# GpSimd completion waits in the Q/K high/low split, and new slots for the next batch's layernorm transposes

A Trainium2 kernel in raw Bass, reviewed for correctness before it was run.

## The reference

~~~python
import numpy as np
import jax
import jax.numpy as jnp
def _softmax(x, axis=-1):
    return jax.nn.softmax(x, axis=axis)
def _gelu(x):
    return jax.nn.gelu(x, approximate=True)
def _silu(x):
    return jax.nn.silu(x)
def _sigmoid(x):
    return jax.nn.sigmoid(x)
def _layernorm(x, axis=-1, eps=1e-5):
    m = jnp.mean(x, axis=axis, keepdims=True)
    v = jnp.var(x, axis=axis, keepdims=True)
    return (x - m) / jnp.sqrt(v + eps)
def _scatter_add(tgt, idx, src, axis=0):
    return tgt.at[idx].add(src)
def _segment_sum(src, seg, n):
    return jax.ops.segment_sum(src, seg, n)
kernel_name = 'mk_adj_preln_d1_adj_512_c73bf2'
def setup_inputs(seed: int = 0):
    np.random.seed(seed)
    _w = jnp.asarray
    def _rec_inputs():
        import jax
        import jax.numpy as jnp
        _gk = jax.random.key(seed)
        x = -0.0002928 + 1 * jax.random.normal(jax.random.fold_in(_gk, 1), (16, 1024, 512), jnp.float32)
        _w = (1.0 + jnp.arange(1024, dtype=jnp.float32)) ** -0.5
        _w = _w / _w.mean()
        _pij = jnp.clip(0.0078125 * _w[:, None] * _w[None, :], 0.0, 1.0)
        _a = jax.random.uniform(jax.random.fold_in(_gk, 2), (1024, 1024)) < _pij
        _a = jnp.logical_or(_a, jnp.eye(1024, dtype=bool))
        _af = _a.astype(jnp.float32)
        adj = _af
        return x, adj
    x, adj = _rec_inputs()
    def _L0_gnn_setup():
        import jax, jax.numpy as jnp
        import numpy as np
        B, N, D = (4, 2048, 512)
        H, HD = (8, 64)
        key = jax.random.key(seed)
        ks = jax.random.split(key, 6)
        x = jax.random.normal(ks[0], (B, N, D), dtype=jnp.float32)
        adj = (jax.random.uniform(ks[1], (N, N)) < 0.1).astype(jnp.float32)
        adj = jnp.maximum(adj, jnp.eye(N, dtype=jnp.float32))
        s = 0.02
        Wq = jax.random.normal(ks[2], (D, H * HD), dtype=jnp.float32) * s
        Wk = jax.random.normal(ks[3], (D, H * HD), dtype=jnp.float32) * s
        Wv = jax.random.normal(ks[4], (D, H * HD), dtype=jnp.float32) * s
        bq = jnp.zeros((H * HD,), dtype=jnp.float32)
        bk = jnp.zeros((H * HD,), dtype=jnp.float32)
        bv = jnp.zeros((H * HD,), dtype=jnp.float32)
        return {'x': x, 'adj': adj, 'Wq': Wq, 'bq': bq, 'Wk': Wk, 'bk': bk, 'Wv': Wv, 'bv': bv}
    _L0_gnn_all = _L0_gnn_setup()
    _L0_gnn_in = {k: v for k, v in _L0_gnn_all.items() if k in ('Wq', 'bq', 'Wk', 'bk', 'Wv', 'bv', )}
    del _L0_gnn_all
    return {
        "x": x,
        "adj": adj,
        "L0_gnn_Wq": _L0_gnn_in["Wq"],
        "L0_gnn_bq": _L0_gnn_in["bq"],
        "L0_gnn_Wk": _L0_gnn_in["Wk"],
        "L0_gnn_bk": _L0_gnn_in["bk"],
        "L0_gnn_Wv": _L0_gnn_in["Wv"],
        "L0_gnn_bv": _L0_gnn_in["bv"],
    }
def reference(x, adj, L0_gnn_Wq, L0_gnn_bq, L0_gnn_Wk, L0_gnn_bk, L0_gnn_Wv, L0_gnn_bv):
    import jax
    import jax.numpy as jnp
    def _L0_gnn_ref(x, adj, Wq, bq, Wk, bk, Wv, bv):
        import jax, jax.numpy as jnp
        import numpy as np
        B, N, D = (4, 2048, 512)
        H, HD = (8, 64)
        b, n, _ = x.shape
        q = (x @ Wq + bq).reshape(b, n, H, HD)
        k = (x @ Wk + bk).reshape(b, n, H, HD)
        v = (x @ Wv + bv).reshape(b, n, H, HD)
        scores = jnp.einsum('bihd,bjhd->bhij', q, k) / jnp.sqrt(jnp.float32(HD))
        mask = jnp.where(adj == 0, jnp.float32(-1000000000.0), jnp.float32(0.0))
        scores = scores + mask[None, None, :, :]
        weights = jax.nn.softmax(scores, axis=-1)
        out = jnp.einsum('bhij,bjhd->bihd', weights, v)
        return out.reshape(b, n, H * HD)
    h = jnp.maximum(_layernorm(x, axis=-1), 0.0)
    x = x + _L0_gnn_ref(h, adj, L0_gnn_Wq, L0_gnn_bq, L0_gnn_Wk, L0_gnn_bk, L0_gnn_Wv, L0_gnn_bv)
    return x
_drawn_inputs = setup_inputs
def setup_inputs(seed=0):
    import zlib
    import numpy as np
    out = dict(_drawn_inputs(seed))
    spreads = {'L0_gnn_bq': (0.0, 0.8), 'L0_gnn_bk': (0.0, 0.8), 'L0_gnn_bv': (0.0, 0.1)}
    factors = {'L0_gnn_Wq': 7.476, 'L0_gnn_Wk': 6.99}
    for name, (base, spread) in spreads.items():
        noise = np.random.default_rng([zlib.crc32(name.encode()), seed]).standard_normal(out[name].shape)
        drawn = base * np.exp(spread * noise) if base else spread * noise
        out[name] = jnp.asarray(drawn.astype(out[name].dtype))
    for name, factor in factors.items():
        out[name] = (out[name] * factor).astype(out[name].dtype)
    return out
~~~

## The kernel before

This version failed with a data race:

~~~text
RaceCondition: Serialization hazard (Pool instruction with Q7 core 4 reading SBUF partitions 64-79 then Pool instruction with Q7 core 0 reading SBUF partitions 64-79): the earlier instruction is Pool instruction #60 and engine Pool is only synchronized with Pool instructions through #59 when the current instruction issues; two Q7 cores both reading, or both writing, the same 16 SBUF partitions at the same time can corrupt data and hang the Pool engine (seen on trn2 hardware). Make the Pool engine wait for the earlier instruction's completion before it issues the current one.
Earlier instruction:
I-454 :  PL TensorTensor wait:S[v_hi]>=8 out=[dt.float32r@vs_set+7232:[[8192, 128], [128, 8], [1, 64]]] in=[dt.float32@vb_set:[[512, 128], [1, 512]], dt.float32@vs_set+7168:[[8192, 128], [128, 8], [1, 64]]] op=AluOpType.subtract  update:S[v_ready]++1
Current instruction:
I-458 :  PL TensorCopy out=[dt.float32r@qB_set+132096:[[2048, 64], [1, 512]]] in=[dt.float32@proj_set+32768:[[512, 64], [1, 512]]]  update:S[qk_high]++1
~~~

~~~python
from contextlib import ExitStack
import numpy as np
import concourse.bass as bass
from concourse import mybir
F32 = mybir.dt.float32
F32R = mybir.dt.float32r
BF16 = mybir.dt.bfloat16
ALU = mybir.AluOpType
ACT = mybir.ActivationFunctionType
AX = mybir.AxisListType
P = 128
B, N, D, H = 16, 1024, 512, 8
HD = D // H
C = D // P
NB = N // P
PAIRS = H // 2
GROUPS = 2 * H
GB = NB // 2
UNITS = GROUPS * NB
SBLOCKS = H * NB
SCALE = float(HD) ** -0.5
EPS = 1e-5
MASKED = 1.0e9
HALF = N // 2
RING = 8
LEAD = 5
LAG = 2
QK_AT = {32 * p + s: (p, k) for p in range(PAIRS) for k, s in enumerate((5, 9, 13, 17))}
HT_SLOTS = (83, 86, 89, 93, 96, 99, 103, 107)
HT_AT = {s: t for t, s in enumerate(HT_SLOTS)}
STATS_AT = {s - 4: t for t, s in enumerate(HT_SLOTS)}
V_FROM = UNITS - 6
V_AT = {V_FROM + j: (1, j) for j in range(6)} | {0: (0, 6), 1: (0, 7)}
V_SPLIT_AT = {s + 1: v for s, v in V_AT.items() if s + 1 < UNITS} | {0: (0, 5)}
XLN = 3
XLN_USES = [len(range(r, NB, XLN)) for r in range(XLN)]
def some(n):
    return not (isinstance(n, int) and n <= 0)
def adj_preln_kernel(nc, x, adj, Wq, bq, Wk, bk, Wv, bv, out):
    with ExitStack() as ctx:
        def sb(name, shape, dt=F32):
            return ctx.enter_context(nc.sbuf_tensor(name, shape, dt))
        def sem(name):
            return ctx.enter_context(nc.semaphore(name))
        wqk_dram = nc.dram_tensor("wqk_split", [PAIRS, P, 2 * C * 2 * P], F32, kind="Internal").ap()
        probs = sb("probs", [P, RING, N])
        mask = sb("mask", [P, NB, N], BF16)
        hT = sb("hT", [P, 2, C, N], F32R)
        vs = sb("vs", [P, NB, H, 2 * HD], F32R)
        qA = sb("qA", [P, N], F32R)
        k1A = sb("k1A", [P, N], F32R)
        k2A = sb("k2A", [P, N], F32R)
        qB = sb("qB", [P, 2, N], F32R)
        k1B = sb("k1B", [P, 2, N], F32R)
        k2B = sb("k2B", [P, 2, N], F32R)
        wv = sb("wv", [P, 2, C, D], F32R)
        wqk = sb("wqk", [P, 2, C, 2, P], F32R)
        pT = sb("pT", [P, 2, 2, GB * P], F32R)
        oT = sb("oT", [P, GB * P])
        xres = sb("xres", [P, 2, NB, P])
        xln = sb("xln", [P, XLN, D])
        proj = sb("proj", [P, HALF])
        vb = sb("vb", [P, D])
        bv_all = sb("bv_all", [P, D])
        bqk = sb("bqk", [P, 2, PAIRS])
        ident = sb("ident", [P, P])
        y = sb("y", [P, 2, GB, HD])
        negmax = sb("negmax", [P, RING])
        rowsum = sb("rowsum", [P, 2 * RING])
        rinv = sb("rinv", [P, 2, GB])
        bn = sb("bn", [P, XLN, nc.vector.BN_STATS_DIM])
        mv = sb("mv", [P, XLN, 2])
        rstd = sb("rstd", [P, XLN])
        negmean = sb("negmean", [P, XLN])
        minus_half = sb("minus_half", [P, 1])
        stage = probs[:, 0:6, :].rearrange("p a n -> p (a n)").rearrange(
            "p (w c n) -> p w c n", w=3, c=C)
        wqk_stage = vs[:, :, :, :].rearrange("p a h d -> p (a h d)").rearrange(
            "p (r w c l n) -> p r w c l n", r=PAIRS, w=2, c=C, l=2)
        S = ctx.enter_context(nc.psum_tensor("S", [P, 2, N], F32))
        T = ctx.enter_context(nc.psum_tensor("T", [P, 2, GB * P], F32))
        O = ctx.enter_context(nc.psum_tensor("O", [P, GB * P], F32))
        misc = ctx.enter_context(nc.psum_tensor("misc", [P, D], F32))
        w_in, adj_in, b_in = sem("w_in"), sem("adj_in"), sem("b_in")
        wv_split, wqk_split, wqk_stored = sem("wv_split"), sem("wqk_split"), sem("wqk_stored")
        w_hi, w_used = sem("w_hi"), sem("w_used")
        mask_made, mask_zero, consts, ident_zero = sem("mask_made"), sem("mask_zero"), sem("consts"), sem("ident_zero")
        bias_made = sem("bias_made")
        wqk_in = sem("wqk_in")
        xln_in = [sem(f"xln_in{r}") for r in range(XLN)]
        xres_in = [sem(f"xres_in{r}") for r in range(2)]
        stored = [sem(f"stored{r}") for r in range(2)]
        bn_done, mv_done, ln_part, ln_done = sem("bn_done"), sem("mv_done"), sem("ln_part"), sem("ln_done")
        h_turned, h_hi, h_lo = sem("h_turned"), sem("h_hi"), sem("h_lo")
        qk_mm, qk_evac, qk_ready = sem("qk_mm"), sem("qk_evac"), sem("qk_ready")
        qk_high, qk_natural, k_doubled = sem("qk_high"), sem("qk_natural"), sem("k_doubled")
        v_mm, v_biased, v_hi, v_ready = sem("v_mm"), sem("v_biased"), sem("v_hi"), sem("v_ready")
        scored, shifted, exped = sem("scored"), sem("shifted"), sem("exped")
        turned, p_hi, p_lo, contracted = sem("turned"), sem("p_hi"), sem("p_lo"), sem("contracted")
        o_copied, o_turned, y_summed, y_scaled, y_added = (
            sem("o_copied"), sem("o_turned"), sem("y_summed"), sem("y_scaled"), sem("y_added"))
        dve_passed, gp_passed, sp_passed = sem("dve_passed"), sem("gp_passed"), sem("sp_passed")
        block = ctx.enter_context(nc.Block())
        def qk_buffers(pair, second):
            if not second:
                return qA[:, :], k1A[:, :], k2A[:, :]
            r = pair % 2
            return qB[:, r, :], k1B[:, r, :], k2B[:, r, :]
        def before(b, slot, is_y, last):
            uses = []
            for s in range(slot + 1):
                if s % NB == LAG:
                    uses.append((s, True, y_summed, GROUPS * b + s // NB))
                if s in V_AT and not (last and s >= V_FROM):
                    nxt, j = V_AT[s]
                    uses.append((s, False, v_biased, NB * (b + nxt) + j + 1))
                if s in QK_AT and not (last and QK_AT[s][0] == PAIRS - 1):
                    p, k = QK_AT[s]
                    uses.append((s, False, qk_evac, 4 * (PAIRS * b + p + 1) + k + 1))
                if s in HT_AT and not last:
                    uses.append((s, False, h_lo, NB * (b + 1) + HT_AT[s] + 1))
            at = [n for n, use in enumerate(uses) if use[:2] == (slot, is_y)][0]
            if at == 0:
                return v_biased, NB * b + 6
            return uses[at - 1][2:]
        @block.sync
        def _(sp):
            def load_xln(b, t):
                sp.sem_inc(sp_passed)
                sp.dma_start(xln[:, t % XLN, :], x[b, t * P:(t + 1) * P, :]).then_inc(xln_in[t % XLN], 16)
            def load_xres(b, p):
                sp.sem_inc(sp_passed)
                src = x[b].rearrange("(i t) c -> t i c", t=P)[:, :, p * P:(p + 1) * P]
                sp.dma_start(xres[:, p % 2], src).then_inc(xres_in[p % 2], 16)
            def load_wqk(p):
                sp.dma_start(wqk[:].rearrange("p w c l n -> p (w c l n)").bitcast(F32),
                             wqk_dram[p]).then_inc(wqk_in, 16)
            def store(b, p):
                sp.sem_inc(sp_passed)
                dst = out[b].rearrange("(i t) c -> t i c", t=P)[:, :, p * P:(p + 1) * P]
                sp.dma_start(dst, xres[:, p % 2]).then_inc(stored[p % 2], 16)
            for t in range(XLN):
                sp.dma_start(xln[:, t, :], x[0, t * P:(t + 1) * P, :]).then_inc(xln_in[t], 16)
            for w, src in enumerate((Wq, Wk, Wv)):
                sp.dma_start(stage[:, w], src.rearrange("(c p) n -> p c n", p=P)).then_inc(w_in, 16)
            for w, src in enumerate((bq, bk)):
                sp.dma_start(bqk[:, w, :], src.rearrange("(r p) -> p r", p=P),
                             allow_slow_non_contiguous=True).then_inc(b_in, 16)
            sp.dma_start(bv_all[:], bv.partition_broadcast(P)).then_inc(b_in, 16)
            sp.wait_ge(wqk_split, 4)
            sp.dma_start(wqk_dram.rearrange("r p n -> p r n"),
                         wqk_stage.rearrange("p r w c l n -> p r (w c l n)").bitcast(F32)).then_inc(wqk_stored, 16)
            sp.wait_ge(w_used, 1)
            sp.dma_start(probs[:, :, :], adj.rearrange("(i p) n -> p i n", p=P)).then_inc(adj_in, 16)
            sp.wait_ge(wqk_stored, 16)
            load_wqk(0)
            for t in range(XLN, NB):
                sp.wait_ge(h_turned, t - XLN + 1)
                load_xln(0, t)
            for p in range(2):
                load_xres(0, p)
            sp.wait_ge(qk_mm, 4)
            load_wqk(1)
            def body(b, first=False, last=False):
                for p in range(PAIRS):
                    if not (first and p == 0):
                        sp.wait_ge(y_added, 4 * (PAIRS * b + p))
                        if p == 0:
                            store(b - 1, PAIRS - 1)
                        else:
                            store(b, p - 1)
                        if not (last and p == PAIRS - 1):
                            r = (p + 1) % 2
                            sp.wait_ge(stored[r], 16 * (2 * b + (p + 1) // 2))
                            if p == PAIRS - 1:
                                load_xres(b + 1, 0)
                            else:
                                load_xres(b, p + 1)
                    if not (last and p >= PAIRS - 2):
                        sp.wait_ge(qk_mm, 4 * (PAIRS * b + p + 1) + 4)
                        load_wqk((p + 2) % PAIRS)
                    if last:
                        continue
                    if p == 1:
                        sp.wait_ge(h_turned, NB * (b + 1))
                        for t in range(XLN):
                            load_xln(b + 1, t)
                    if p == 2:
                        for t in range(XLN, NB):
                            sp.wait_ge(h_turned, NB * (b + 1) + t - XLN + 1)
                            load_xln(b + 1, t)
            body(0, first=True)
            with sp.Fori(1, B - 1) as b:
                body(b)
            body(B - 1, last=True)
            sp.wait_ge(y_added, GROUPS * B)
            store(B - 1, PAIRS - 1)
            for r in range(2):
                sp.wait_ge(stored[r], 16 * B * PAIRS // 2)
        @block.gpsimd
        def _(gp):
            gp.memset(ident[:], 0.0).then_inc(ident_zero, 1)
            gp.memset(minus_half[:], -0.5).then_inc(ident_zero, 1)
            gp.wait_ge(ident_zero, 2)
            gp.affine_select(out=ident[:], in_=ident[:], compare_op=ALU.not_equal, fill=1.0, base=0,
                             pattern=[[-1, P]], channel_multiplier=1).then_inc(consts, 1)
            def normalise(b, t):
                r, n = t % XLN, NB * b + t
                gp.wait_ge(mv_done, n + 1)
                gp.sem_inc(gp_passed)
                gp.tensor_scalar(rstd[:, r:r + 1], mv[:, r, 1:2], EPS, None, ALU.add).then_inc(ln_part, 1)
                gp.tensor_scalar(negmean[:, r:r + 1], mv[:, r, 0:1], -1.0, None, ALU.mult).then_inc(ln_part, 1)
                gp.wait_ge(ln_part, 3 * n + 2)
                gp.tensor_tensor(rstd[:, r:r + 1], rstd[:, r:r + 1], minus_half[:], ALU.pow).then_inc(ln_part, 1)
                gp.wait_ge(ln_part, 3 * n + 3)
                gp.sem_inc(gp_passed)
                gp.tensor_scalar(xln[:, r, :], xln[:, r, :], negmean[:, r:r + 1], rstd[:, r:r + 1],
                                 ALU.add, ALU.mult).then_inc(ln_done, 1)
            def split_v(b, j):
                gp.wait_ge(v_hi, NB * b + j + 1)
                v3 = vs[:, j, :, :].bitcast(F32)
                gp.tensor_tensor(vs[:, j, :, HD:], vb[:].rearrange("p (h d) -> p h d", h=H),
                                 v3[:, :, :HD], ALU.subtract).then_inc(v_ready, 1)
            def split_qk(b, p, k):
                n = 4 * (PAIRS * b + p) + k
                cols = slice(k // 2 * HALF, (k // 2 + 1) * HALF)
                gp.wait_ge(qk_evac, n + 1)
                gp.sem_inc(gp_passed)
                for second in range(2):
                    q, k1, _ = qk_buffers(p, second)
                    rows = slice(HD * second, HD * second + HD)
                    done = gp.tensor_copy((k1 if k % 2 else q)[rows, cols], proj[rows, :])
                    done.then_inc(qk_high, 1)
                if k % 2:
                    gp.wait_ge(qk_high, 2 * n + 2)
                    for second in range(2):
                        _, k1, k2 = qk_buffers(p, second)
                        rows = slice(HD * second, HD * second + HD)
                        done = gp.tensor_tensor(k2[rows, cols], proj[rows, :], k1[rows, cols].bitcast(F32),
                                                ALU.subtract)
                    done.then_inc(qk_natural, 2)
            def finish(b, g):
                n, r, p = GROUPS * b + g, g % 2, (g // 4) % 2
                gp.wait_ge(y_summed, n + 1)
                gp.tensor_tensor(y[:, r], y[:, r], rinv[:, r, :].unsqueeze(2).to_broadcast([P, GB, HD]),
                                 ALU.mult).then_inc(y_scaled, 1)
                gp.wait_ge(y_scaled, n + 1)
                if g % 4 == 0:
                    gp.wait_ge(xres_in[p], 16 * (2 * b + (g // 8) + 1))
                cols = HD * ((g // 2) % 2)
                dst = xres[:, p, GB * (g % 2):GB * (g % 2) + GB, cols:cols + HD]
                gp.tensor_tensor(dst, dst, y[:, r], ALU.add).then_inc(y_added, 1)
            for t in range(NB):
                normalise(0, t)
            for k in range(4):
                split_qk(0, 0, k)
            for j in range(5):
                split_v(0, j)
            def body(b, first=False, last=False):
                for u in range(UNITS):
                    if u in STATS_AT and not last:
                        normalise(b + 1, STATS_AT[u])
                    if u in V_SPLIT_AT and not (last and u > V_FROM):
                        nxt, j = V_SPLIT_AT[u]
                        split_v(b + nxt, j)
                    if u in QK_AT and not (last and QK_AT[u][0] == PAIRS - 1):
                        split_qk(b, QK_AT[u][0] + 1, QK_AT[u][1])
                    if u % NB == LAG and not (first and u == LAG):
                        if u == LAG:
                            finish(b - 1, GROUPS - 1)
                        else:
                            finish(b, u // NB - 1)
            body(0, first=True)
            with gp.Fori(1, B - 1) as b:
                body(b)
            body(B - 1, last=True)
            finish(B - 1, GROUPS - 1)
        @block.tensor
        def _(pe):
            def turn_h(b, t, free=None):
                pe.wait_ge(ln_done, NB * b + t + 1)
                if free:
                    pe.wait_ge(*free)
                for c in range(C):
                    mm = pe.transpose(misc[:, c * P:(c + 1) * P], xln[:, t % XLN, c * P:(c + 1) * P], ident[:])
                mm.then_inc(h_turned, 1)
            def project_qk(b, p, k, free):
                w, half = k % 2, k // 2
                pair = PAIRS * b + p
                cols = slice(half * HALF, (half + 1) * HALF)
                pe.wait_ge(h_lo, NB * (b + p // PAIRS) + GB * (half + 1))
                pe.wait_ge(wqk_in, 16 * (pair + 1))
                pe.wait_ge(*free)
                parts = [(c, wl, hl) for c in range(C) for wl, hl in ((0, 0), (0, 1), (1, 0))]
                for n, (c, wl, hl) in enumerate(parts):
                    mm = pe.matmul(misc[:], wqk[:, w, c, wl, :], hT[:, hl, c, cols],
                                   start=n == 0, stop=n == len(parts) - 1)
                mm.then_inc(qk_mm, 1)
            def project_v(b, j, free):
                pe.wait_ge(h_lo, NB * (b + 1))
                pe.wait_ge(*free)
                if isinstance(b, int) and b == 0:
                    pe.wait_ge(wv_split, 1)
                parts = [(c, wl, hl) for c in range(C) for wl, hl in ((0, 0), (1, 0), (0, 1))]
                for n, (c, wl, hl) in enumerate(parts):
                    mm = pe.matmul(misc[:], hT[:, hl, c, j * P:(j + 1) * P], wv[:, wl, c, :],
                                   start=n == 0, stop=n == len(parts) - 1)
                mm.then_inc(v_mm, 1)
            def score(b, s):
                n = SBLOCKS * b + s
                q, k1, k2 = qk_buffers(s // 16, (s // 8) % 2)
                i = s % NB
                pe.wait_ge(qk_ready, 4 * (PAIRS * b + s // 16 + 1))
                if some(n - 1):
                    pe.wait_ge(exped, n - 1)
                for half in range(2):
                    cols = slice(half * HALF, (half + 1) * HALF)
                    dst = S[:, s % 2, cols]
                    pe.matmul(dst, q[:, i * P:(i + 1) * P], k1[:, cols], start=True, stop=False)
                    mm = pe.matmul(dst, q[:, i * P:(i + 1) * P], k2[:, cols], start=False, stop=True)
                mm.then_inc(scored, 1)
            def turn_probs(b, u):
                n, g, j = UNITS * b + u, u // NB, u % NB
                if j == 0:
                    pe.wait_ge(exped, GB * (GROUPS * b + g + 1))
                if some(n - 1):
                    pe.wait_ge(p_lo, n - 1)
                for i in range(GB):
                    mm = pe.transpose(T[:, u % 2, i * P:(i + 1) * P],
                                      probs[:, (GB * g + i) % RING, j * P:(j + 1) * P], ident[:])
                mm.then_inc(turned, 1)
            def contract(b, u):
                n, g, j, head = UNITS * b + u, u // NB, u % NB, u // (2 * NB)
                if g == 0:
                    pe.wait_ge(v_ready, NB * b + j + 1)
                if j == 0 and some(GROUPS * b + g):
                    pe.wait_ge(o_copied, GROUPS * b + g)
                pe.wait_ge(p_lo, n + 1)
                for part in range(2):
                    mm = pe.matmul(O[:], vs[:, j, head, :], pT[:, u % 2, part, :],
                                   start=(j == 0 and part == 0), stop=(j == NB - 1 and part == 1))
                mm.then_inc(contracted, 1)
            def turn_out(b, g, free):
                pe.wait_ge(o_copied, GROUPS * b + g + 1)
                pe.wait_ge(*free)
                for i in range(GB):
                    mm = pe.transpose(misc[:, i * P:(i + 1) * P], oT[:, i * P:(i + 1) * P], ident[:])
                mm.then_inc(o_turned, 1)
            pe.wait_ge(consts, 1)
            for t in range(NB):
                turn_h(0, t, (h_lo, t) if t else None)
            for k in range(4):
                project_qk(0, 0, k, (qk_evac, k) if k else (h_lo, NB))
            for s in range(LEAD):
                score(0, s)
            for j in range(6):
                project_v(0, j, (v_biased, j) if j else (qk_evac, 4))
            def body(b, first=False, last=False):
                for u in range(UNITS):
                    if u < LAG:
                        if not first:
                            contract(b - 1, UNITS - LAG + u)
                    else:
                        contract(b, u - LAG)
                    if u == LAG and not first:
                        turn_out(b - 1, GROUPS - 1, before(b, u, True, last))
                    if u > LAG and u % NB == LAG:
                        turn_out(b, u // NB - 1, before(b, u, True, last))
                    turn_probs(b, u)
                    s = u // 2 + LEAD
                    if u % 2 == 0 and s < SBLOCKS:
                        score(b, s)
                    if u % 2 == 0 and s >= SBLOCKS and not last:
                        score(b + 1, s - SBLOCKS)
                    if u in V_AT and not (last and u >= V_FROM):
                        nxt, j = V_AT[u]
                        project_v(b + nxt, j, before(b, u, False, last))
                    if u in QK_AT and not (last and QK_AT[u][0] == PAIRS - 1):
                        p, k = QK_AT[u]
                        project_qk(b, p + 1, k, before(b, u, False, last))
                    if u in HT_AT and not last:
                        turn_h(b + 1, HT_AT[u], before(b, u, False, last))
            body(0, first=True)
            with pe.Fori(1, B - 1) as b:
                body(b)
            body(B - 1, last=True)
            for u in range(UNITS - LAG, UNITS):
                contract(B - 1, u)
            turn_out(B - 1, GROUPS - 1, (y_summed, GROUPS * B - 1))
        @block.scalar
        def _(act):
            def copy_out(b, g):
                n = GROUPS * b + g
                act.wait_ge(contracted, NB * (n + 1))
                if some(n):
                    act.wait_ge(o_turned, n)
                act.copy(oT[:], O[:]).then_inc(o_copied, 1)
            def probs_hi(b, u):
                n = UNITS * b + u
                act.wait_ge(turned, n + 1)
                if some(n - 1):
                    act.wait_ge(contracted, n - 1)
                act.copy(pT[:, u % 2, 0, :], T[:, u % 2, :]).then_inc(p_hi, 1)
            def exponential(b, s):
                n = SBLOCKS * b + s
                free = NB * (GROUPS * b + s // GB - 1)
                if some(free):
                    act.wait_ge(turned, free)
                act.wait_ge(shifted, n + 1)
                act.activation(probs[:, s % RING, :], S[:, s % 2, :], ACT.Exp,
                               bias=negmax[:, s % RING:s % RING + 1], scale=-1.0,
                               accum_out=rowsum[:, s % (2 * RING):s % (2 * RING) + 1]).then_inc(exped, 1)
            def evacuate_qk(b, p, k):
                w, pair = k % 2, PAIRS * b + p
                act.wait_ge(qk_mm, 4 * pair + k + 1)
                if some(4 * pair + k):
                    act.wait_ge(qk_ready, 4 * pair + k)
                if k % 2 == 0 and some(4 * pair + k):
                    act.wait_ge(qk_natural, 4 * pair + k)
                act.activation(proj[:], misc[:], ACT.Identity, bias=bqk[:, w, p % PAIRS:p % PAIRS + 1],
                               scale=-SCALE if w == 0 else 1.0).then_inc(qk_evac, 1)
            def double_k(b, p, k, second):
                cols = slice(k // 2 * HALF, (k // 2 + 1) * HALF)
                _, k1, _ = qk_buffers(p, second)
                at = HD if second else 0
                if not second:
                    act.wait_ge(qk_evac, 4 * (PAIRS * b + p) + k + 1)
                act.copy(k1[HD - at:2 * HD - at, cols], proj[at:at + HD, :]).then_inc(k_doubled, 1)
            def h_high(b, t):
                act.wait_ge(h_turned, NB * b + t + 1)
                act.activation(hT[:, 0, :, t * P:(t + 1) * P], misc[:].rearrange("p (c n) -> p c n", c=C),
                               ACT.Relu).then_inc(h_hi, 1)
            def v_high(b, j):
                act.wait_ge(v_biased, NB * b + j + 1)
                act.copy(vs[:, j, :, :HD], vb[:].rearrange("p (h d) -> p h d", h=H)).then_inc(v_hi, 1)
            act.wait_ge(bias_made, 1)
            for t in range(NB):
                h_high(0, t)
            for k in range(4):
                evacuate_qk(0, 0, k)
                if k % 2:
                    double_k(0, 0, k, 0)
                    double_k(0, 0, k, 1)
            for s in range(LEAD - 1):
                exponential(0, s)
            act.wait_ge(wqk_stored, 16)
            for j in range(5):
                v_high(0, j)
            def body(b, first=False, last=False):
                for u in range(UNITS):
                    if u == 1 and not first:
                        copy_out(b - 1, GROUPS - 1)
                    if u > 1 and u % NB == 1:
                        copy_out(b, u // NB - 1)
                    probs_hi(b, u)
                    s = u // 2 + LEAD - 1
                    if u % 2 == 0 and s < SBLOCKS:
                        exponential(b, s)
                    if u % 2 == 0 and s >= SBLOCKS and not last:
                        exponential(b + 1, s - SBLOCKS)
                    if u in V_SPLIT_AT and not (last and u > V_FROM):
                        nxt, j = V_SPLIT_AT[u]
                        v_high(b + nxt, j)
                    if u in QK_AT and not (last and QK_AT[u][0] == PAIRS - 1):
                        evacuate_qk(b, QK_AT[u][0] + 1, QK_AT[u][1])
                    for second in range(2):
                        v = u - 2 - second
                        if v in QK_AT and QK_AT[v][1] % 2 and not (last and QK_AT[v][0] == PAIRS - 1):
                            double_k(b, QK_AT[v][0] + 1, QK_AT[v][1], second)
                    if u in HT_AT and not last:
                        h_high(b + 1, HT_AT[u])
            body(0, first=True)
            with act.Fori(1, B - 1) as b:
                body(b)
            body(B - 1, last=True)
            copy_out(B - 1, GROUPS - 1)
        @block.vector
        def _(dve):
            def stats(b, t):
                r, n = t % XLN, NB * b + t
                dve.wait_ge(xln_in[r], 16 * (XLN_USES[r] * b + t // XLN + 1))
                if some(n - XLN + 1):
                    dve.wait_ge(ln_done, n - XLN + 1)
                dve.bn_stats(bn[:, r, :], xln[:, r, :]).then_inc(bn_done, 1)
                dve.wait_ge(bn_done, n + 1)
                dve.sem_inc(dve_passed)
                dve.bn_aggr(mv[:, r, :], bn[:, r, :]).then_inc(mv_done, 1)
            def h_low(b, t):
                dve.wait_ge(h_hi, NB * b + t + 1)
                cols = slice(t * P, (t + 1) * P)
                dve.scalar_tensor_tensor(hT[:, 1, :, cols], misc[:].rearrange("p (c n) -> p c n", c=C), 0.0,
                                         hT[:, 0, :, cols].bitcast(F32), ALU.max, ALU.subtract).then_inc(h_lo, 1)
            def low_across(b, p, k, second):
                n = 4 * (PAIRS * b + p) + k
                cols = slice(k // 2 * HALF, (k // 2 + 1) * HALF)
                q, k1, k2 = qk_buffers(p, second)
                hi, lo = (k1, k2) if k % 2 else (q, q)
                at = HD if second else 0
                dve.wait_ge(qk_high, 2 * n + 1 + second)
                if second and k % 2:
                    dve.wait_ge(k_doubled, n + 1)
                    dve.wait_ge(qk_natural, n + 1)
                done = dve.tensor_tensor(lo[HD - at:2 * HD - at, cols], proj[at:at + HD, :],
                                         hi[at:at + HD, cols].bitcast(F32), ALU.subtract)
                if second:
                    done.then_inc(qk_ready, 1)
            def bias_v(b, j):
                n = NB * b + j
                dve.wait_ge(v_mm, n + 1)
                if some(n):
                    dve.wait_ge(v_ready, n)
                dve.tensor_tensor(vb[:], misc[:], bv_all[:], ALU.add).then_inc(v_biased, 1)
            def shift(b, s):
                n = SBLOCKS * b + s
                dve.wait_ge(scored, n + 1)
                dve.sem_inc(dve_passed)
                dve.tensor_tensor_reduce(S[:, s % 2, :], S[:, s % 2, :], mask[:, s % NB, :], 1.0,
                                         3.0e38, ALU.add, ALU.min,
                                         negmax[:, s % RING:s % RING + 1]).then_inc(shifted, 1)
            def probs_low(b, u):
                dve.wait_ge(p_hi, UNITS * b + u + 1)
                dve.tensor_tensor(pT[:, u % 2, 1, :], T[:, u % 2, :], pT[:, u % 2, 0, :].bitcast(F32),
                                  ALU.subtract).then_inc(p_lo, 1)
            def sum_parts(b, g):
                n, r = GROUPS * b + g, g % 2
                if some(n - 1):
                    dve.wait_ge(y_added, n - 1)
                dve.wait_ge(exped, GB * (n + 1))
                at = GB * g % (2 * RING)
                dve.reciprocal(rinv[:, r, :], rowsum[:, at:at + GB])
                dve.wait_ge(o_turned, n + 1)
                dve.tensor_reduce(y[:, r], misc[:].rearrange("p (i l d) -> p i d l", i=GB, l=2),
                                  AX.X, ALU.add).then_inc(y_summed, 1)
            dve.wait_ge(b_in, 48)
            dve.tensor_scalar(bqk[:, 0, :], bqk[:, 0, :], -SCALE, None, ALU.mult).then_inc(bias_made, 1)
            dve.wait_ge(w_in, 48)
            for w in range(2):
                src = stage[:, w].rearrange("p c (r n) -> p c r n", r=PAIRS)
                for r in range(PAIRS):
                    hi = dve.tensor_copy(wqk_stage[:, r, w, :, 0, :], src[:, :, r, :])
                hi.then_inc(w_hi, 1)
            dve.tensor_copy(wv[:, 0], stage[:, 2]).then_inc(w_hi, 1)
            dve.wait_ge(w_hi, 3)
            for w in range(2):
                src = stage[:, w].rearrange("p c (r n) -> p c r n", r=PAIRS)
                for r in range(PAIRS):
                    lo = dve.tensor_tensor(wqk_stage[:, r, w, :, 1, :], src[:, :, r, :],
                                           wqk_stage[:, r, w, :, 0, :].bitcast(F32), ALU.subtract)
                lo.then_inc(wqk_split, 2)
            dve.tensor_tensor(wv[:, 1], stage[:, 2], wv[:, 0].bitcast(F32), ALU.subtract).then_inc(wv_split, 1)
            dve.wait_ge(wv_split, 1)
            dve.sem_inc(w_used, 1)
            for t in range(NB):
                stats(0, t)
                if t >= 1:
                    h_low(0, t - 1)
            h_low(0, NB - 1)
            dve.wait_ge(adj_in, 16)
            for i in range(NB):
                last = dve.tensor_scalar(mask[:, i, :], probs[:, i, :], 0.0, MASKED, ALU.is_equal, ALU.mult)
            last.then_inc(mask_made, 1)
            dve.wait_ge(mask_made, 1)
            for k in range(4):
                low_across(0, 0, k, 0)
                low_across(0, 0, k, 1)
            for s in range(LEAD):
                shift(0, s)
            for j in range(6):
                bias_v(0, j)
            def body(b, first=False, last=False):
                for u in range(UNITS):
                    if u == LAG and not first:
                        sum_parts(b - 1, GROUPS - 1)
                    if u > LAG and u % NB == LAG:
                        sum_parts(b, u // NB - 1)
                    probs_low(b, u)
                    s = u // 2 + LEAD
                    if u % 2 == 0 and s < SBLOCKS:
                        shift(b, s)
                    if u % 2 == 0 and s >= SBLOCKS and not last:
                        shift(b + 1, s - SBLOCKS)
                    if u in V_AT and not (last and u >= V_FROM):
                        nxt, j = V_AT[u]
                        bias_v(b + nxt, j)
                    for second in range(2):
                        v = u - 2 - second
                        if v in QK_AT and not (last and QK_AT[v][0] == PAIRS - 1):
                            low_across(b, QK_AT[v][0] + 1, QK_AT[v][1], second)
                    if u - 1 in HT_AT and not last:
                        h_low(b + 1, HT_AT[u - 1])
                    if u in STATS_AT and not last:
                        stats(b + 1, STATS_AT[u])
            body(0, first=True)
            with dve.Fori(1, B - 1) as b:
                body(b)
            body(B - 1, last=True)
            sum_parts(B - 1, GROUPS - 1)
_INS = ["x", "adj", "L0_gnn_Wq", "L0_gnn_bq", "L0_gnn_Wk", "L0_gnn_bk", "L0_gnn_Wv", "L0_gnn_bv"]
def kernel(**inputs):
    import concourse.bacc as bacc
    from concourse.bass_utils import run_bass_kernel_spmd
    nc = bacc.Bacc("TRN2", target_bir_lowering=False, num_devices=1)
    arrays, args = {}, []
    for name in _INS:
        a = np.ascontiguousarray(inputs[name])
        arrays[f"in_{name}"] = a
        args.append(nc.dram_tensor(f"in_{name}", a.shape, mybir.dt.from_np(a.dtype), kind="ExternalInput").ap())
    args.append(nc.dram_tensor("out_0", (B, N, D), F32, kind="ExternalOutput").ap())
    adj_preln_kernel(nc, *args)
    r = run_bass_kernel_spmd(nc, [arrays], core_ids=[0])
    return r.results[0]["out_0"]
~~~

## The change

The change makes GpSimd finish each half-partition instruction of `split_qk` before the next Pool instruction that maps Q7 cores to partitions differently. `qk_high` and `qk_natural` now count single instructions, and GpSimd waits on its own increments. Two entries of `HT_SLOTS` move earlier, so that the shared `misc` bank is drained before the output transpose that follows. The arithmetic is unchanged.

~~~diff
--- before.py
+++ after.py
@@ -25,9 +25,9 @@
 RING = 8
 LEAD = 5
 LAG = 2
 QK_AT = {32 * p + s: (p, k) for p in range(PAIRS) for k, s in enumerate((5, 9, 13, 17))}
-HT_SLOTS = (83, 86, 89, 93, 96, 99, 103, 107)
+HT_SLOTS = (83, 86, 88, 92, 96, 99, 103, 107)
 HT_AT = {s: t for t, s in enumerate(HT_SLOTS)}
 STATS_AT = {s - 4: t for t, s in enumerate(HT_SLOTS)}
 V_FROM = UNITS - 6
 V_AT = {V_FROM + j: (1, j) for j in range(6)} | {0: (0, 6), 1: (0, 7)}
@@ -228,18 +228,20 @@
                 gp.sem_inc(gp_passed)
                 for second in range(2):
                     q, k1, _ = qk_buffers(p, second)
                     rows = slice(HD * second, HD * second + HD)
-                    done = gp.tensor_copy((k1 if k % 2 else q)[rows, cols], proj[rows, :])
-                    done.then_inc(qk_high, 1)
+                    gp.tensor_copy((k1 if k % 2 else q)[rows, cols], proj[rows, :]).then_inc(qk_high, 1)
+                    gp.wait_ge(qk_high, 2 * n + 1 + second)
+                    if not (k % 2 and second):
+                        gp.sem_inc(gp_passed)
                 if k % 2:
-                    gp.wait_ge(qk_high, 2 * n + 2)
                     for second in range(2):
                         _, k1, k2 = qk_buffers(p, second)
                         rows = slice(HD * second, HD * second + HD)
-                        done = gp.tensor_tensor(k2[rows, cols], proj[rows, :], k1[rows, cols].bitcast(F32),
-                                                ALU.subtract)
-                    done.then_inc(qk_natural, 2)
+                        gp.tensor_tensor(k2[rows, cols], proj[rows, :], k1[rows, cols].bitcast(F32),
+                                         ALU.subtract).then_inc(qk_natural, 1)
+                        gp.wait_ge(qk_natural, n + second)
+                gp.sem_inc(gp_passed)
             def finish(b, g):
                 n, r, p = GROUPS * b + g, g % 2, (g // 4) % 2
                 gp.wait_ge(y_summed, n + 1)
                 gp.tensor_tensor(y[:, r], y[:, r], rinv[:, r, :].unsqueeze(2).to_broadcast([P, GB, HD]),
~~~

## The check

The check is the build for the chip, then a run in the instruction-level simulator with its race detector on. The run must end, and the outputs must be finite and agree with the reference within bounds. The ways it can end:

A. it passes
B. a data race: two accesses to the same memory (SBUF, PSUM or DRAM) that nothing orders, a PSUM bank conflict among them
C. a semaphore race: a wait that different increments can meet, or an increment or clear that is not ordered with a wait and can change what the wait sees
D. deadlock or hang: instructions wait on each other for ever, whether the build finds the cycle, the simulator stops, or the run times out
E. NaN or inf turns up in an output or on the way
F. wrong values: finite, but they differ from the reference by more than the check allows
G. a read of memory that was never written or still holds another tile's data, or an access out of bounds
H. the build refuses the kernel: no space, an operand or instruction that the hardware rules do not allow, or a check of the builder such as low-precision accumulation
I. the chip stops the program with an error

## The review, before the run

**Pool core mapping (the reported race).** `normalise`, `split_v` and `finish` cover 128 partitions, so core 4 serves 64-79. The `second=1` instructions of `split_qk` start at partition 64 with 64 rows, and the message shows core 0 reading 64-79 there. Both the entry to and the exit from such an instruction need a completion wait. The Trainium skill's GPSIMD page says consecutive Pool instructions are no barrier between cores.
- Entry: `gp.wait_ge(qk_high, 2 * n + 1 + second)` with `second=0` plus `sem_inc` now stands between the first copy and the second. The message counts Pool progress as one number ("through #59"). Waiting for the first copy therefore also covers the `split_v` before it.
- Exit, k even: wait for `2n+2`, then `sem_inc`.
- Exit, k odd: the wait for `2n+2` precedes the first subtract. The last subtract is followed by the wait for `qk_natural >= n+1` and a `sem_inc`.
- Between the two halves the same cores 0-3 work, so no second core touches the same partitions.

**Counts.** `qk_high` gains two per n, so 2n+1 and 2n+2 are exact. `qk_natural` gains two per odd k. Before k=1 it is 4·pair = n-1, and before k=3 it is 4·pair+2 = n-1. The waits `n + second` are therefore n and n+1, each exact. The consumers still fit: `low_across` asks for n+1, and `evacuate_qk` asks for 4·pair+k at even k. Only Pool increments either semaphore. The self-waits need nothing from another engine, so they add no cycle.

**Split buffers.** `proj` is rewritten only after `qk_ready >= n`. That follows DVE's waits on `qk_high`, plus `k_doubled` and `qk_natural` at odd k. qA/k1A/k2A are last read by score 16p+7 at slot 32p+4, and the projection comes at 32p+5 in PE order. Every writer is chained behind `qk_mm`. qB alternates by pair.

**Slot move and `misc`.** The output transpose runs at slots ≡ 2 mod 8. DVE runs `sum_parts` at the start of such a slot, while `h_low` for an HT slot s runs at the end of DVE slot s+1. An HT slot ≡ 1 mod 8 is fatal: with 89, PE's `turn_out` at 90 waits for an `h_lo` that DVE issues only after `sum_parts` at 90.
- The new slots mod 8 are 3, 6, 0, 4, 0, 3, 7, 3, so none is 1.
- Consecutive `misc` users are 81 QK, 82 y, 83, 86, 88, 90 y, 92, 96, 98 y, 99, 101 QK, 103, 105 QK, 106 y, 107, 109 QK. Each is consumed at an engine slot that precedes the next PE write.
- No two non-y users share a slot, so the lookup in `before` is unique. At b=0 slot 5 it yields `y_summed >= 0`, but `turn_probs(5)` has already waited for `p_lo >= 4`, which is behind `bias_v(0,7)` on DVE.

**Layernorm feed.** Statistics move to 79, 82, 84, 88, 92, 95, 99, 103. Tile 3 at slot 88 needs the load released by the transpose at 83. Tile 5 at 95 needs 88, tile 6 at 99 needs 92, and tile 7 at 103 needs 96. The projection at 101 needs tiles 0-3, done at DVE 93. The one at 109 needs tile 7, done at 108. `hT` has its last old reader at slot 81, before the first overwrite at 83.

**Rest, checked and found safe.**
- S, T and pT: two buffers each, guarded by `exped`, `p_lo` and `contracted`.
- O and oT: guarded by `o_copied` and `o_turned`.
- `vs`: PE contracts block j before it projects the next batch's block j (slots 122-127, 0, 1).
- `y` and `rinv`: `y_added >= n-1`; in-order DVE completion covers the reciprocal.
- xres: load and store counts match 2b + pair//2 + 1; the final wait is 512.
- PSUM is exactly eight banks. SBUF is unchanged.
- Numerics: hi/lo splits on every product.

**Least trusted.** The body after slot 5 of batch 0 lies beyond the reported stop, so the slot-83-to-113 interleaving deserves the least trust. Every wait there resolves to the same slot or an earlier one.

A 0.77, B 0.08, C 0.02, D 0.07, E 0.01, F 0.03, G 0.01, H 0.01, I 0.00

Forecast: A

## The result

The version passed the check.

## Why

The race in the earlier run decides the central point. Its message names a `split_v` subtract (`wait:S[v_hi]>=8`, so j = 7 of batch 0) and a copy into `qB_set+132096`. That offset is 64 rows of 2048 plus 1024, the upper-half copy of pair 1 with k = 0, which the code issues at slot 5. Both touched partitions 64-79, through Q7 core 4 first and core 0 second, and Pool was synchronised only through #59.

**Entry to the upper half.** The wait `gp.wait_ge(qk_high, 2 * n + 1 + second)` now follows every copy. With `second` = 0 it stands before the copy that starts at partition 64. It names the lower-half copy, not `split_v`. It still covers `split_v`, because an instruction completes only when all eight cores have signalled, and each core takes its shares in order. Placing the wait only after the second copy would have left the reported pair unordered.

**Exit from the upper half.** For even k, the wait for 2n+2 and the `sem_inc` stand before whatever 128-partition instruction comes next. For odd k, the last Pool work is the subtract into `k2[64:128]`. It is followed by `gp.wait_ge(qk_natural, n + second)`, which is n+1, and by `gp.sem_inc(gp_passed)`. Without that wait, `finish` at slot 10 would follow the upper half of slot 9 with the other core mapping and no direct wait. Whether another engine's semaphores would have ordered it is not run.

**Counts.** `qk_natural` used to rise by 2 on the second subtract and now rises by 1 on each. Before k = 1 it is 4·pair, which is n-1, and before k = 3 it is 4·pair+2, again n-1. The waits for n and n+1 are therefore exact. `low_across` still asks for n+1 and `evacuate_qk` for 4·pair+k at even k, so neither is released by the first subtract alone. Keeping `then_inc(qk_natural, 2)` on the last subtract only, with the new wait for n after the first, would have stopped Pool on its own semaphore.

**The slot moves.** With tile 2 at slot 89, DVE's slot 90 would hold `sum_parts` first and `h_low` for tile 2 later. PE's slot 90 would hold `turn_out`, whose `before` entry is that tile's `h_lo`. `sum_parts` would wait for `o_turned` from `turn_out`, and `turn_out` would wait for `h_lo` from the `h_low` behind `sum_parts`: a cycle. This is read from the code and was not run, since the earlier run stopped at a race whose current instruction belongs to slot 5 of batch 0. At slot 88, `h_low` is in DVE's slot 89, ahead of `sum_parts`.

QK slots may be 1 mod 8 (105, then the output transpose at 106). ACT empties `misc` in `evacuate_qk` at slot 105, and its `qk_ready` wait is met by the `low_across` at DVE slot 104.

**Not settled.** The two parts of the change were never run apart. The code shows no need for moving 93 to 92. The earlier run shows that the reported pair needed ordering; no run shows which of the other new waits and `sem_inc(gp_passed)` lines are necessary.

## On a chip

The pass leaves open how exactly a chip rounds the float32r high parts on which every high/low split rests; nothing shown settles that. It also leaves open `rinv`, whose `reciprocal` carries no increment of its own and reaches GpSimd only behind the later `y_summed`. The Trainium skill's page on VectorE perf modes measured stale same-engine reads without a semaphore, but not this cross-engine form, and no chip run is shown.

## The review in hindsight

The forecast was right. The deciding step was to treat entry to and exit from the upper-half instructions as two separate edges, and then to put numbers on the redistributed `qk_natural`: n-1 before each odd k, waits at n and n+1. The argument that waiting for the first copy also covers `split_v` was drawn from the wording of the race message, and in the passing run the race detector accepted it.

The other useful step was following `misc` by engine order and finding that an HT slot of 1 mod 8 closes a cycle. One step is asserted without its reason: the list contains "105 QK, 106 y", also a slot of 1 mod 8, and the review says that each user is consumed in time but not why that pair is. The reason is that ACT drains it within slot 105, whereas `h_low` runs one DVE slot later. The same question arises at slots 9 and 17 of every 32.

B was kept at 0.08 and D at 0.07, which fits a change touching both Pool ordering and a shared bank.

## What to carry to other kernels

On GpSimd, an instruction that starts at another partition can hand the same partitions to a different Q7 core, so check for a completion wait between it and each earlier or later instruction with another core mapping, not just its neighbours: here the lower-half copy stood between the two that raced. In this run the race detector took a wait for a later Pool instruction's completion as covering an earlier one; check which instruction each wait names and what it is meant to cover. When one increment of 2 becomes two of 1, recompute the value before each wait and every consumer's threshold.
